# A change to a kernel

A Trainium2 kernel in raw Bass. Each change is traced through the code before it is run; then its result is given, and at the end why.

## The inputs

From the reference program:

~~~python
kernel_name = 'mk_adaln_attn_ffn_d1_seqx_r8_7aa033'
~~~

The reference program's inputs, by name, type and shape:

~~~text
x: float32 [4, 256, 128]
cond_1024: float32 [4, 128]
L0_cond_W_z: float32 [128, 128]
L0_cond_U_z: float32 [128, 128]
L0_cond_C_z: float32 [128, 128]
L0_cond_b_z: float32 [128]
L0_cond_W_r: float32 [128, 128]
L0_cond_U_r: float32 [128, 128]
L0_cond_C_r: float32 [128, 128]
L0_cond_b_r: float32 [128]
L0_cond_W: float32 [128, 128]
L0_cond_U: float32 [128, 128]
L0_cond_C: float32 [128, 128]
L0_cond_b: float32 [128]
L0_cond2_router_W: float32 [256, 8]
L0_cond2_router_bias: float32 [8]
L0_cond2_w1: float32 [128, 256]
L0_cond2_w3: float32 [128, 256]
L0_cond2_w2: float32 [256, 128]
L0_cond2_W1e: float32 [8, 128, 128]
L0_cond2_W2e: float32 [8, 128, 128]
L0_ffn_n1_w: float32 [128]
L0_ffn_n2_w: float32 [128]
L0_ffn_wq: float32 [128, 128]
L0_ffn_wk: float32 [128, 128]
L0_ffn_wv: float32 [128, 128]
L0_ffn_wo: float32 [128, 128]
L0_ffn_qn_w: float32 [8]
L0_ffn_kn_w: float32 [8]
L0_ffn_gate_w: float32 [4, 128]
L0_ffn_e0_up: float32 [256, 128]
L0_ffn_e0_down: float32 [128, 256]
L0_ffn_e1_w1: float32 [256, 128]
L0_ffn_e1_w2: float32 [256, 128]
L0_ffn_e1_down: float32 [128, 256]
L0_ffn_e2_l1: float32 [256, 128]
L0_ffn_e2_l2: float32 [256, 256]
L0_ffn_e2_l3: float32 [256, 256]
L0_ffn_e2_l4: float32 [128, 256]
L0_ffn_e3_down: float32 [128, 128]
L0_ffn_e3_up: float32 [256, 128]
L0_ffn_e3_out: float32 [128, 256]
~~~

## The kernel

This version passes the check below. Parts that the changes do not touch are left out, as marked.

~~~python
from contextlib import ExitStack
import concourse.bass as bass
from concourse import mybir
F32 = mybir.dt.float32
BF16 = mybir.dt.bfloat16
U32 = mybir.dt.uint32
ALU = mybir.AluOpType
ACT = mybir.ActivationFunctionType
X = mybir.AxisListType.X
P = 128
B, T, D = 4, 256, 128
TC = P // B
NC = T // TC
E1, E2 = 8, 4
HEADS, HD = 16, 8
G = 4
HG = HEADS // G
M_ZERO = 32
EPS = 1.1920929e-07
NEG = -1e30
FLT_MAX = 3.4028234663852886e38
REC = [("W_z", P), ("W_r", P), ("W", P), ("U_z", P), ("U_r", P), ("U", P), ("C_z", P), ("C_r", P), ("C", P)]
VEC = [("b_z", 1), ("b_r", 1), ("b", 1), ("n1", 1), ("n2", 1), ("cond", B), ("rbias", E1), ("qn", HD), ("kn", HD)]
CST = [("ident", P), ("inv", NC * TC), ("head_f", HEADS), ("head_p", HG), ("pick_t", TC), ("count8", 8),
       ("mask", (2 * NC - 1) * TC)]
MIX = [("rw_x", E1), ("rw_c", E1), ("w1", 2 * P), ("w3", 2 * P), ("w2", 2 * P), ("up", E1 * P), ("down", E1 * P)]
FFN = [("wq", P), ("wk", P), ("wv", P), ("wo", P),
# ... lines 28 to 31 left out
    at, found = 0, {}
# ... lines 33 to 36 left out
def build(nc, xT, rec, vec, cst, mix, ffn, out):
    with ExitStack() as ctx:
        def sb(name, *shape, dt=F32):
            return ctx.enter_context(nc.sbuf_tensor(name, [P, *shape], dt))
        def bank(name):
            return ctx.enter_context(nc.psum_tensor(name, [P, 512], F32))
        def sem(name):
            return ctx.enter_context(nc.semaphore(name))
# ... lines 45 to 49 left out
        def part(pack, name, lo=0, n=None):
            t, found = packs[pack]
            a, b = found[name]
            return t[:, a + lo:(b if n is None else a + lo + n)]
# ... lines 54 to 69 left out
        x1 = sb("x1", P)
        x1t = sb("x1t", P)
        sm = sb("sm", 64)
        ix1, ix2 = sb("ix1", 8, dt=U32), sb("ix2", 8, dt=U32)
        comb = sb("comb", E1)
        th_sh, s_a, s_h = sb("th_sh", 2, P), sb("s_a", 2, P), sb("s_h", 2, P)
        ge = sb("ge", E1, P)
        acc = sb("acc", P)
        x2 = sb("x2", P)
        sq = sb("sq", 2 * P)
        rs = sb("rs", 8)
        hn, hn_f = sb("hn", P), sb("hn_f", P)
        ss_h, r_h = sb("ss_h", 2 * HEADS), sb("r_h", 2 * HEADS)
        q_n, q_s, k_n = sb("q_n", P), sb("q_s", P), sb("k_n", P)
        v_n, k_f, q_f = sb("v_n", P), sb("k_f", P), sb("q_f", B, TC)
# ... lines 85 to 103 left out
        bk_r, bk_z, bk_h = bank("bk_r"), bank("bk_z"), bank("bk_h")
        b0, b1, b2, b3, b4 = (bank(f"b{i}") for i in range(5))
# ... lines 106 to 111 left out
        names = """r_acc z_acc h_acc r_act z_act h_act g_ready kept_ready new_ready h_ready run_ready left""".split()
        R = [{n: sem(f"{n}_{k}") for n in names} for k in ("even", "odd")]
        cleared = sem("cleared")
        names = """mean_ready x1_ready lg_ps nl_ready sig_e dchain dchain2 dchain3 e_ready comb_ready x1t_ps x1t_ready sh_ps sh_th sa_ready
            sh_ready up_ps ge_ready shd_ps dn_ps acc_ready x2_ready ms_ready r1_ready hn_ready hn_ps hnf_ready qk_ps v_ps
            sq_ready ssh_ready rh_ready qn_ready qs_ready kn_ready qt_ps kt_ps qm_ready qf_ready kf_ready vn_ready kc_ready vc_ready
            sc_ps nmax_ready pe_ready pt_ps pt_ready pv_ps inv_ready aom_ready ao_ps aof_ready wo_ps x3_ready
            ms2_ready r2_ready xn_ready xn_ps xnf_ready gt_ps ge_nl ge_e wts_ready hid_ps hid_ready e1_ps
            e1_th ea_ready eh_ready o_ps moe_ready base_ready x3c_ready fin_free parts_done""".split()
        S = {n: sem(n) for n in names}
# ... lines 122 to 126 left out
        def pacer(*programs):
            due = [next(p, None) for p in programs]
            def advance(step):
                for n, p in enumerate(programs):
                    while due[n] is not None and due[n] <= step:
                        due[n] = next(p, None)
            return advance
        def merge(*programs, after=None):
            advance = pacer(*programs)
            for t in range(2 * TC):
                advance((t + 1) / 2 - 0.25)
                advance((t + 1) / 2 - 0.05)
                if after:
                    after((t + 1) / 2)
        def earlier(program, steps):
            for step in program:
                yield step - steps
        LOOPS = ((2, 2 + NC // 2, NC // 2), (2 + NC // 2, NC, NC - 2))
        def begin(engine, name, go, n):
            engine.wait_ge(go, n)
            engine.sem_inc(begun[name], 1)
# ... lines 148 to 155 left out
        def chunks(engine, name, one_pass):
            def both(c, k, nk):
                begin(engine, name, cleared, c - 1)
                one_pass(c, R[k], R[1 - k], nk)
            one_pass(0, R[0], None, None)
            one_pass(1, R[1], R[0], None)
            for lo, hi, nk in LOOPS:
                with engine.Fori(lo, hi - 1, 2) as c:
                    both(c, 0, nk)
                    both(c + 1, 1, nk)
        ALL = 1e9
        WINDOW, WINDOW_BOTH, WINDOW_TAIL = 1000, 1300, 0
        def bcast(ap, axis, shape):
            return ap.unsqueeze(axis).to_broadcast(shape)
        def tile_cols(tile):
            return bass.ds(tile * P, P)
        @block.tensor
        def _(pe):
            streamed = [0]
            window = [WINDOW]
            def keep_clock(bk):
                while streamed[0] < window[0]:
                    n = min(3 * P, window[0] - streamed[0])
                    mm(bk[:, P:P + n], idle[:, 0:P], idle[:, 0:n], start=False)
                streamed[0] = 0
            def table_load():
                streamed[0] -= 3000
            def mm(o, w, r, start=True, stop=True):
                streamed[0] += o.free_size() * w.shape[0] * (4 if w.dtype == F32 else 1) // P
                return pe.matmul(o, w, r, start=start, stop=stop, skip_group_check=True)
            def transpose(o, x):
                streamed[0] += P
                return pe.transpose(o, x, ident)
# ... lines 189 to 191 left out
            def at(bk, t):
                return bk[:, t:P:TC]
            def gru(advance, c, R, before):
                streamed[0] = 0
                for t in range(TC):
                    if t == 0 and not before:
                        mm(at(bk_r, t), u_half[:, 1, :], h2[:, 0, :], start=False).then_inc(R["r_acc"], 1)
                    else:
                        last, n = (R, t) if t else (before, TC)
                        pe.wait_ge(last["kept_ready"], n)
                        mm(at(bk_r, t), u_half[:, 3, :], kept[:, t % 2, :], start=False)
                        advance(t - 0.4)
                        keep_clock(bk_r)
                        pe.wait_ge(last["new_ready"], n)
                        mm(at(bk_r, t), u_half[:, 1, :], new[:, t % 2, :], start=False).then_inc(R["r_acc"], 1)
                        pe.wait_ge(last["h_ready"], n)
                    mm(at(bk_z, t), u_half[:, 0, :], h2[:, t % 2, :], start=False).then_inc(R["z_acc"], 1)
                    if t == 0:
                        if before:
                            pe.wait_ge(before["h_act"], TC)
                        fill(2, bk_h, c)
                    enter(pe, "pe", t, c)
                    advance(t + 0.1 if t < TC - 1 else ALL)
                    leave(pe, t, before)
                    keep_clock(bk_h)
                    pe.wait_ge(R["g_ready"], t + 1)
                    mm(at(bk_h, t), u_half[:, 2, :], g_in[:, t % 2, :], start=False).then_inc(R["h_acc"], 1)
                pe.wait_ge(R["r_act"], TC)
                fill(1, bk_r, c + 1)
                pe.wait_ge(R["z_act"], TC)
                fill(0, bk_z, c + 1)
            def setup():
                yield 20.1
                pe.wait_ge(in_mix, 16)
                pe.wait_ge(cr_ready, 1)
                mm(b1[:, 0:E1], cond_rep[:, :, :], part("mix", "rw_c")).then_inc(rc_ps, 1)
            def part1(i):
                yield 0.6
                pe.wait_ge(S["x1_ready"], 1)
                mm(b0[:, 0:E1], x1[:, :], part("mix", "rw_x")).then_inc(S["lg_ps"], 1)
                transpose(b1[:, 0:P], x1[:, :]).then_inc(S["x1t_ps"], 1)
                for e in range(E1):
                    yield 1.1 + e / 2
                    if e < 2:
                        pe.wait_ge(S[("nl_ready", "x1t_ready")[e]], 1)
                    else:
                        pe.wait_ge(S["ge_ready"], e - 1)
                    mm((b0, b1)[e % 2][:, 0:P], part("mix", "up", e * P, P), x1[:, :]).then_inc(S["up_ps"], 1)
                for j, bk in enumerate((b0, b1)):
                    yield 5.1 + j
                    pe.wait_ge(S["ge_ready"], E1 - 1 + j)
                    mm(bk[:, 0:P], part("mix", "w1", j * P, P), x1[:, :])
                    yield 5.6 + j
                    mm(bk[:, P:2 * P], part("mix", "w3", j * P, P), x1[:, :]).then_inc(S["sh_ps"], 1)
                yield 7.6
                pe.wait_ge(S["sh_ready"], 2)
                mm(b0[:, 0:P], s_h[:, 0, :], part("mix", "w2", 0, P), stop=False)
                yield 8.1
                mm(b0[:, 0:P], s_h[:, 1, :], part("mix", "w2", P, P), start=False).then_inc(S["shd_ps"], 1)
                for e in range(E1):
                    yield 8.6 + e / 2
                    if e == 0:
                        pe.wait_ge(S["ge_ready"], E1)
                    else:
                        pe.wait_ge(S["acc_ready"], e)
                    mm((b1, b0)[e % 2][:, 0:P], ge[:, e, :], part("mix", "down", e * P, P)).then_inc(S["dn_ps"], 1)
                yield 14.6
                pe.wait_ge(S["hn_ready"], 1)
                transpose(b0[:, 0:P], hn[:, :]).then_inc(S["hn_ps"], 1)
                yield 15.1
                pe.wait_ge(S["hnf_ready"], 1)
                mm(b1[:, 0:P], hn_f[:, :], part("ffn", "wq"))
                mm(b1[:, P:2 * P], hn_f[:, :], part("ffn", "wk")).then_inc(S["qk_ps"], 1)
                yield 15.6
                mm(b0[:, 0:P], hn_f[:, :], part("ffn", "wv")).then_inc(S["v_ps"], 1)
                yield 20.6
                pe.wait_ge(S["vn_ready"], 1)
                pe.wait_ge(S["kn_ready"], 1)
                transpose(b0[:, 0:P], k_n[:, :]).then_inc(S["kt_ps"], 1)
                yield 21.1
                pe.wait_ge(S["qs_ready"], 1)
                transpose(b1[:, 0:P], q_s[:, :]).then_inc(S["qt_ps"], 1)
            def attention(i, nk, banks=(b2,)):
                keys = nk * TC
                ao = b4[:, :].rearrange("p (b g f) -> p b g f", b=B, g=G)
                rounds = (nk + 3) // 4
                def scores(m):
                    if m == 0:
                        pe.wait_ge(S["kc_ready"], 1)
# ... lines 281 to 304 left out
                              v_c[:, (c * G + g) * P:(c * G + g + 1) * P], start=(c == 0), stop=(c == nk - 1))
                    if c == nk - 1:
                        last.then_inc(S["pv_ps"], 1)
                lead = 1.5 * (len(banks) - 1)
                pieces = [(4.6 + 1.5 * m - lead, scores, (m,)) for m in range(2 * G)]
                for g in range(G):
                    at = 7.6 + 3 * g
                    pieces += [(at + (1.0, 2.0, 2.5, 3.0)[c // 2], values, (g, c)) for c in range(nk)]
                    pieces += [(at + (0.5, 2.0)[n], turn, (g, n)) for n in range(rounds)]
                if lead == 0:
                    pieces.append((5.6, table_load, ()))
                for at, piece, args in sorted(pieces, key=lambda p: p[0]):
                    yield round(at, 1)
                    piece(*args)
# ... lines 319 to 335 left out
                def f(name, k=0):
                    return part("ffn", name, k * P, P)
# ... lines 338 to 405 left out
            chunks(pe, "pe", one_pass)
            def busy(*levels):
                def after(step):
                    window[0] = [n for start, n in levels if step > start][-1]
                    keep_clock(bk_h)
                return after
            begin(pe, "pe", parts_go, NC)
            merge(part1(NC - 1), attention(NC - 2, NC, (b2, bk_z)), after=busy((0, 0)))
            pe.drain().then_inc(S["parts_done"], 1)
            streamed[0] = -8500
            keep_clock(bk_h)
            begin(pe, "pe", parts_go, NC + 1)
            merge(earlier(mixture((b0, b1, bk_r), apart=True), 23), attention(NC - 1, NC, (b2, bk_z)), after=busy((0, 0)))
            pe.drain().then_inc(S["parts_done"], 1)
            begin(pe, "pe", parts_go, NC + 2)
            merge(earlier(mixture(apart=True), 23), after=busy((0, 0)))
        @block.scalar
        def _(act):
            def at(bk, t):
                return bk[:, t:P:TC]
            def gru(advance, c, R, before):
                for t in range(TC):
                    act.wait_ge(R["r_acc"], t + 1)
                    act.activation(tr[:, t % 2, :], at(bk_r, t), ACT.Tanh, scale=0.5).then_inc(R["r_act"], 1)
                    act.wait_ge(R["z_acc"], t + 1)
                    act.activation(tz[:, t % 2, :], at(bk_z, t), ACT.Tanh, scale=0.5).then_inc(R["z_act"], 1)
                    enter(act, "act", t, c)
                    advance(t + 0.3 if t < TC - 1 else ALL)
                    leave(act, t, before)
                    act.wait_ge(R["h_acc"], t + 1)
                    act.activation(th[:, t % 2, :], at(bk_h, t), ACT.Tanh).then_inc(R["h_act"], 1)
                    if t < TC - 1:
                        advance(t + 0.7)
            def part1(i):
                yield 1.3
                act.wait_ge(S["base_ready"], 1)
                act.wait_ge(S["x1t_ps"], 1)
                act.copy(x1t[:, :], b1[:, 0:P]).then_inc(S["x1t_ready"], 1)
                for e in range(E1):
                    yield 1.3 + e // 2 + 0.4 * (e % 2)
                    act.wait_ge(S["up_ps"], e + 1)
                    act.activation(ge[:, e, :], (b0, b1)[e % 2][:, 0:P], ACT.Gelu).then_inc(S["ge_ready"], 1)
                for j, bk in enumerate((b0, b1)):
                    yield 5.7 + j
                    act.wait_ge(S["sh_ps"], j + 1)
                    act.activation(th_sh[:, j, :], bk[:, 0:P], ACT.Tanh, scale=0.5).then_inc(S["sh_th"], 1)
                yield 14.7
                act.wait_ge(S["hn_ps"], 1)
                act.copy(hn_f[:, :], b0[:, 0:P]).then_inc(S["hnf_ready"], 1)
                yield 15.7
                act.wait_ge(S["qk_ps"], 1)
                act.activation(sq[:, :], b1[:, 0:2 * P], ACT.Square).then_inc(S["sq_ready"], 1)
                yield 16.3
                act.wait_ge(S["v_ps"], 1)
                act.copy(v_n[:, :], b0[:, 0:P]).then_inc(S["vn_ready"], 1)
                yield 20.7
                act.wait_ge(S["kt_ps"], 1)
                act.copy(k_f[:, :], b0[:, 0:P]).then_inc(S["kf_ready"], 1)
                yield 21.3
                act.wait_ge(S["qt_ps"], 1)
                act.copy(q_f[:, :, :], b1[:, 0:P].rearrange("p (b t) -> p b t", b=B)).then_inc(S["qf_ready"], 1)
            def attention(i, nk, banks=(b2,)):
                keys = nk * TC
                rounds = (nk + 3) // 4
                yield 0.7
                act.copy(k_c[:, tile_cols(i)], k_f[:, :]).then_inc(S["kc_ready"], 1)
                def cache_v(b):
                    rows = slice(TC * b, TC * (b + 1))
                    act.copy(v_c[rows, bass.ds(i * (G * P), G * P)].rearrange("p (g b f) -> p g b f", g=G, b=B)[:, :, b, :],
                             v_n[rows, :].rearrange("p (g f) -> p g f", g=G)).then_inc(S["vc_ready"], 1)
                def exps(n):
                    g, b = n // B, n % B
                    act.wait_ge(S["nmax_ready"], n // 2 + 1)
                    if b == 0 and g >= 2:
                        act.wait_ge(S["pt_ps"], (g - 1) * rounds)
                    o = p_e[:, g % 2, :].rearrange("p (c b t) -> p c b t", b=B, t=TC)[:, 0:nk, b, :]
                    cols = slice((n % 2) * keys, (n % 2 + 1) * keys)
                    act.activation(o, banks[n // 2 % len(banks)][:, cols].rearrange("p (c t) -> p c t", t=TC), ACT.Exp,
                                   bias=nmax[:, n:n + 1],
                                   accum_out=psum_r[:, b * G + g:b * G + g + 1]).then_inc(S["pe_ready"], 1)
                def spread(g, n, m):
                    act.wait_ge(S["pt_ps"], g * rounds + n + 1)
                    if g >= 2 and n == 0 and m == 0:
                        act.wait_ge(S["pv_ps"], g - 1)
                    if 4 * n + 2 * m < nk:
                        lo = n * 512 + m * 256
                        act.copy(p_t[:, g % 2, lo:lo + 256], b3[:, m * 256:m * 256 + 256]).then_inc(S["pt_ready"], 1)
                for g in range(G + 1):
                    at = 5.3 + 3 * g
                    yield at
                    if g < G:
                        exps(4 * g)
                    if g:
                        spread(g - 1, 0, 0)
                    yield at + 0.4
                    if g < G:
                        exps(4 * g + 1)
                    if g == 0:
                        yield at + 0.7
                        cache_v(0)
                        cache_v(1)
                    else:
                        spread(g - 1, 0, 1)
                    if g < G:
                        yield at + 1.4
                        exps(4 * g + 2)
                    if g and rounds == 2:
                        yield at + 1.4
                        spread(g - 1, 1, 0)
                    if g < G:
                        yield at + 2.0
                        exps(4 * g + 3)
                    if g == 0:
                        yield at + 2.4
                        cache_v(2)
                        cache_v(3)
                    if g and rounds == 2:
                        yield at + 2.0
                        spread(g - 1, 1, 1)
                yield 21.3
                act.wait_ge(S["ao_ps"], 1)
                act.copy(ao_f[:, :], b2[:, 0:P]).then_inc(S["aof_ready"], 1)
            def mixture(banks=(b2, b3, b4), apart=False):
                ba, bb, bc = banks
                yield 23.7
                act.wait_ge(S["xn_ps"], 1)
                act.copy(xn_f[:, :], ba[:, 0:P]).then_inc(S["xnf_ready"], 1)
                def gelu(n):
                    act.wait_ge(S["hid_ps"], n + 1)
                    act.activation(gf[:, n, :], (ba, bb)[n % 2][:, 0:P], ACT.Gelu).then_inc(S["hid_ready"], 1)
                def tanh(j):
                    act.wait_ge(S["e1_ps"], j + 1)
                    act.activation(th_e[:, j, :], bc[:, 0:P], ACT.Tanh, scale=0.5).then_inc(S["e1_th"], 1)
                yield 24.3
                gelu(0)
                yield 24.7
                gelu(1)
                gelu(2)
                yield 25.3
                gelu(3)
                tanh(0)
                yield 25.7
                gelu(4)
                yield 26.3
                gelu(5)
                tanh(1)
                yield 26.7
                gelu(6)
                yield 27.3
                gelu(7)
                gelu(8)
                yield 27.7
                gelu(9)
                yield 28.3
                gelu(10)
# ... lines 561 to 565 left out
                    gru(pacer(part1(0)) if before else pacer(), c, R, before)
            chunks(act, "act", one_pass)
            begin(act, "act", parts_go, NC)
            merge(part1(NC - 1), attention(NC - 2, NC, (b2, bk_z)))
            act.drain().then_inc(S["parts_done"], 1)
            begin(act, "act", parts_go, NC + 1)
            merge(earlier(mixture((b0, b1, bk_r), apart=True), 23), attention(NC - 1, NC, (b2, bk_z)))
            act.drain().then_inc(S["parts_done"], 1)
            begin(act, "act", parts_go, NC + 2)
            merge(earlier(mixture(apart=True), 23))
        @block.vector
        def _(dve):
            def gru(advance, c, R, before):
                def add_run(t):
                    dve.wait_ge(R["h_ready"], t + 1)
                    if t >= 1:
                        dve.wait_ge(R["run_ready"], t)
                    prev = (t - 1) % TC
                    dve.tensor_tensor(run[:, :, t], run[:, :, prev], h2[:, (t + 1) % 2, :],
                                      ALU.add).then_inc(R["run_ready"], 1)
                for t in range(TC):
                    h, nxt = h2[:, t % 2, :], (t + 1) % 2
                    dve.wait_ge(R["r_act"], t + 1)
                    if t >= 1:
                        dve.wait_ge(R["h_ready"], t)
                    elif before:
                        dve.wait_ge(before["h_ready"], TC)
                    dve.scalar_tensor_tensor(g_in[:, t % 2, :], tr[:, t % 2, :], 1.0, h, ALU.add,
                                             ALU.mult).then_inc(R["g_ready"], 1)
                    enter(dve, "dve", t, c)
                    advance(t + 0.2)
                    if t >= 1:
                        add_run(t - 1)
                    dve.wait_ge(R["z_act"], t + 1)
                    dve.scalar_tensor_tensor(kept[:, nxt, :], tz[:, t % 2, :], 1.0, h, ALU.subtract,
                                             ALU.mult).then_inc(R["kept_ready"], 1)
                    advance(t + 0.4 if t < TC - 1 else ALL)
                    leave(dve, t, before)
                    dve.wait_ge(R["h_act"], t + 1)
                    dve.scalar_tensor_tensor(new[:, nxt, :], tz[:, t % 2, :], 1.0, th[:, t % 2, :], ALU.add,
                                             ALU.mult).then_inc(R["new_ready"], 1)
                    dve.wait_ge(R["new_ready"], t + 1)
                    dve.scalar_tensor_tensor(h2[:, nxt, :], kept[:, nxt, :], -0.5, new[:, nxt, :], ALU.mult,
                                             ALU.add).then_inc(R["h_ready"], 1)
                    if t < TC - 1:
                        advance(t + 0.8)
                add_run(TC - 1)
            def chained(name):
                count = [0]
                def step(ins):
                    count[0] += 1
                    ins.then_inc(S[name], 1)
                def after():
                    dve.wait_ge(S[name], count[0])
                return step, after
            count8 = part("cst", "count8")
            def setup():
                yield 15.8
                dve.wait_ge(in_ffn, 16)
                for lo, hi, w in (("wq", "wv", "n1"), ("gate", "e3_down", "n2")):
                    t, found = packs["ffn"]
                    cols = t[:, found[lo][0]:found[hi][1]]
                    dve.tensor_scalar(cols, cols, part("vec", w), None, ALU.mult).then_inc(dve_setup, 1)
                    yield 17.8
                yield 21.4
                dve.wait_ge(rc_ps, 1)
                dve.tensor_copy(route_c[:, :], b1[:, 0:E1]).then_inc(dve_setup, 1)
            def part1(i, last_run, alone=False):
# ... lines 634 to 641 left out
                yield 0.4
                dve.wait_ge(S["mean_ready"], 1)
                dve.tensor_tensor(x1[:, :], mean[:, :, :].rearrange("p b t -> p (b t)"), x_sb[:, tile_cols(i)],
                                  ALU.add).then_inc(S["x1_ready"], 1)
                nl, e1, s, sel, mx, first, mask, q = (sm[:, 8 * k:8 * k + 8] for k in range(8))
                yield 0.8
                dve.wait_ge(S["lg_ps"], 1)
                dve.scalar_tensor_tensor(nl, b0[:, 0:E1], -1.0, route_c[:, :], ALU.mult,
                                         ALU.subtract).then_inc(S["nl_ready"], 1)
                def swiglu(j, bk):
                    yield 5.8 + j
                    dve.wait_ge(S["sh_th"], j + 1)
                    dve.scalar_tensor_tensor(s_a[:, j, :], th_sh[:, j, :], 1.0, bk[:, 0:P], ALU.add,
                                             ALU.mult).then_inc(S["sa_ready"], 1)
                    yield 6.2 + j
                    dve.wait_ge(S["sa_ready"], j + 1)
                    dve.tensor_tensor(s_h[:, j, :], s_a[:, j, :], bk[:, P:2 * P], ALU.mult).then_inc(S["sh_ready"], 1)
                yield 3.2
                dve.wait_ge(S["sig_e"], 1)
                step(dve.tensor_scalar(e1, e1, 1.0, None, ALU.add))
                yield 3.4
# ... lines 663 to 680 left out
                after()
                den, ok = q[:, 0:1], q[:, 1:2]
                step(dve.scalar_tensor_tensor(sel, mask, 1.0, s, ALU.mult, ALU.mult, accum_out=den))
                yield from swiglu(0, b0)
                yield 6.2
                after()
                step(dve.tensor_scalar(ok, den, 1e-9, None, ALU.is_gt))
                step(dve.tensor_scalar(q[:, 2:3], den, 1e-9, None, ALU.add))
                yield 6.4
                after()
                step(dve.reciprocal(q[:, 3:4], q[:, 2:3]))
                step(dve.tensor_scalar(q[:, 4:5], ok, -0.5, 0.5, ALU.mult, ALU.add))
                yield from swiglu(1, b1)
                after()
                step(dve.tensor_tensor(q[:, 5:6], q[:, 3:4], ok, ALU.mult))
                yield 7.4
                step(dve.tensor_scalar(first, mask, q[:, 4:5], None, ALU.mult))
                yield 7.8
                after()
                dve.scalar_tensor_tensor(comb[:, :], sel, q[:, 5:6], first, ALU.mult,
                                         ALU.add).then_inc(S["comb_ready"], 1)
                yield 8.4
                dve.wait_ge(S["shd_ps"], 1)
                dve.tensor_scalar(acc[:, :], b0[:, 0:P], 0.5, None, ALU.mult).then_inc(S["acc_ready"], 1)
                dve.wait_ge(S["comb_ready"], 1)
                for e in range(E1):
                    yield 8.8 + e / 2
                    dve.wait_ge(S["dn_ps"], e + 1)
                    dve.wait_ge(S["acc_ready"], e + 1)
                    dve.scalar_tensor_tensor(acc[:, :], (b1, b0)[e % 2][:, 0:P], comb[:, e:e + 1], acc[:, :], ALU.mult,
                                             ALU.add).then_inc(S["acc_ready"], 1)
                yield 12.8
                dve.wait_ge(S["acc_ready"], E1 + 1)
                dve.wait_ge(S["base_ready"], 1)
                dve.tensor_scalar(x2[:, :], acc[:, :], 1.0 / 3.0, None, ALU.mult).then_inc(S["x2_ready"], 1)
                yield 13.2
                dve.wait_ge(S["x2_ready"], 1)
# ... lines 718 to 721 left out
                dve.tensor_scalar(rs[:, 1:2], rs[:, 0:1], 1.0 / D, EPS, ALU.mult, ALU.add).then_inc(S["ms_ready"], 1)
                yield 14.2
                dve.wait_ge(S["r1_ready"], 1)
                dve.tensor_scalar(hn[:, :], x2[:, :], rs[:, 2:3], None, ALU.mult).then_inc(S["hn_ready"], 1)
# ... lines 726 to 729 left out
                after()
                dve.tensor_scalar(ss_h[:, :], ss_h[:, :], 1.0 / HD, EPS, ALU.mult, ALU.add).then_inc(S["ssh_ready"], 1)
                def heads(ap):
                    return ap.rearrange("p (h d) -> p h d", d=HD)
                yield 19.8
                dve.wait_ge(S["rh_ready"], 1)
                dve.tensor_tensor(heads(k_n[:, :]), heads(b1[:, P:2 * P]), bcast(r_h[:, HEADS:], 2, [P, HEADS, HD]),
                                  ALU.mult).then_inc(S["kn_ready"], 1)
                yield 20.2
                dve.tensor_tensor(heads(q_n[:, :]), heads(b1[:, 0:P]), bcast(r_h[:, 0:HEADS], 2, [P, HEADS, HD]),
                                  ALU.mult).then_inc(S["qn_ready"], 1)
                yield 20.8
                dve.wait_ge(S["qn_ready"], 1)
                dve.tensor_tensor(q_s[:, :], q_n[:, :], qk_scale[:, :], ALU.mult).then_inc(S["qs_ready"], 1)
            def attention(i, nk, banks=(b2,), late=False):
                step, after = chained("dchain2")
                keys = nk * TC
                def take_over(at):
                    yield at[0]
                    dve.tensor_copy(x3[:, :], x2[:, :]).then_inc(S["x3c_ready"], 1)
                    yield at[1]
                    dve.tensor_tensor(base[:, :], x2[:, :], x1t[:, :], ALU.add).then_inc(S["base_ready"], 1)
                if not late:
                    yield from take_over((0.8, 1.2))
                for m in range(2 * G):
                    yield 4.8 + 1.5 * m + (0.1 if m % 2 else 0.0)
                    dve.wait_ge(S["sc_ps"], m + 1)
                    dve.tensor_reduce(nmax[:, 2 * m:2 * m + 2], banks[m % len(banks)][:, 0:2 * keys].rearrange("p (n k) -> p n k", n=2),
                                      X, ALU.max, negate=True).then_inc(S["nmax_ready"], 1)
                yield 17.2
                dve.wait_ge(S["pe_ready"], B * G)
                dve.reciprocal(inv_sum[:, :], psum_r[:, :]).then_inc(S["inv_ready"], 1)
                if late:
                    yield from take_over((18.2, 18.4))
                for h in range(HG):
                    yield (19.8, 20.2, 20.4, 20.8)[h]
                    dve.wait_ge(S["inv_ready"], 1)
                    dve.wait_ge(S["pv_ps"], G)
                    o = ao_m[:, :, :, h * HD:(h + 1) * HD].rearrange("p b g d -> p (b g) d")
                    s_ = b4[:, :].rearrange("p (n f) -> p n f", f=32)[:, :, h * HD:(h + 1) * HD]
                    dve.scalar_tensor_tensor(o, s_, part("cst", "head_p", h, 1), bcast(inv_sum[:, :], 2, [P, 16, HD]),
                                             ALU.mult, ALU.mult).then_inc(S["aom_ready"], 1)
                yield 21.8
                dve.wait_ge(S["wo_ps"], 1)
                dve.wait_ge(S["x3c_ready"], 1)
                dve.tensor_tensor(x3[:, M_ZERO:], x3[:, M_ZERO:], b3[:, M_ZERO:P], ALU.add).then_inc(S["x3_ready"], 1)
                dve.wait_ge(S["base_ready"], 1)
                dve.tensor_tensor(base[:, M_ZERO:], base[:, M_ZERO:], b3[:, M_ZERO:P], ALU.add).then_inc(S["base_ready"], 1)
                yield 22.2
                dve.wait_ge(S["x3_ready"], 1)
                step(dve.scalar_tensor_tensor(sq2[:, :], x3[:, :], 1.0, x3[:, :], ALU.mult, ALU.mult,
                                              accum_out=rs2[:, 3:4]))
                yield 22.4
                after()
                dve.tensor_scalar(rs2[:, 4:5], rs2[:, 3:4], 1.0 / D, EPS, ALU.mult, ALU.add).then_inc(S["ms2_ready"], 1)
                yield 23.4
                dve.wait_ge(S["r2_ready"], 1)
                dve.tensor_scalar(xn[:, :], x3[:, :], rs2[:, 5:6], None, ALU.mult).then_inc(S["xn_ready"], 1)
# ... lines 788 to 790 left out
                def swiglu(j, at):
                    yield at[0]
                    dve.wait_ge(S["e1_th"], j + 1)
                    dve.scalar_tensor_tensor(e_a[:, j, :], th_e[:, j, :], 1.0, bc[:, 0:P], ALU.add,
                                             ALU.mult).then_inc(S["ea_ready"], 1)
                    yield at[1]
                    dve.wait_ge(S["ea_ready"], j + 1)
                    dve.tensor_tensor(e_h[:, j, :], e_a[:, j, :], bc[:, P:2 * P], ALU.mult).then_inc(S["eh_ready"], 1)
# ... lines 799 to 883 left out
                    gru(pacer(part1(0, before, alone=True) if before else setup()), c, R, before)
            chunks(dve, "dve", one_pass)
            begin(dve, "dve", parts_go, NC)
            merge(part1(NC - 1, R[1]), attention(NC - 2, NC, (b2, bk_z)))
            dve.drain().then_inc(S["parts_done"], 1)
            begin(dve, "dve", parts_go, NC + 1)
            merge(earlier(mixture((b0, b1, bk_r), apart=True), 23), attention(NC - 1, NC, (b2, bk_z), late=True))
            dve.drain().then_inc(S["parts_done"], 1)
            begin(dve, "dve", parts_go, NC + 2)
            merge(earlier(mixture(apart=True), 23))
# ... lines 894 to 902 left out
                pool.tensor_tensor(sm[:, 8:16], e_const[:, :], sm[:, 0:8], ALU.pow).then_inc(S["sig_e"], 1)
            def part1():
                pool.wait_ge(S["ms_ready"], 1)
                pool.tensor_tensor(rs[:, 2:3], rs[:, 1:2], neg_half[:, 0:1], ALU.pow).then_inc(S["r1_ready"], 1)
                pool.wait_ge(S["ssh_ready"], 1)
                pool.tensor_tensor(r_h[:, :], ss_h[:, :], neg_half[:, :], ALU.pow).then_inc(S["rh_ready"], 1)
# ... lines 909 to 996 left out
def kernel(**inputs):
# ... lines 998 to 1002 left out
    def rows(w):
        return np.concatenate(np.split(w, w.shape[0] // P, axis=0), axis=1)
    def square(w):
        return np.concatenate([w[k * P:(k + 1) * P, j * P:(j + 1) * P] for j in range(2) for k in range(2)], axis=1)
# ... lines 1007 to 1012 left out
    mix = [a[m + "router_W"][:P], a[m + "router_W"][P:], a[m + "w1"], a[m + "w3"], rows(a[m + "w2"]),
           *a[m + "W1e"], *a[m + "W2e"]]
    ffn = [a[f + "wq"].T, a[f + "wk"].T, a[f + "wv"].T, a[f + "wo"].T,
           a[f + "gate_w"].T, a[f + "e0_up"].T, a[f + "e1_w1"].T, a[f + "e1_w2"].T, a[f + "e2_l1"].T, a[f + "e3_down"].T,
           rows(a[f + "e0_down"].T), rows(a[f + "e1_down"].T), square(a[f + "e2_l2"].T), square(a[f + "e2_l3"].T),
           rows(a[f + "e2_l4"].T), a[f + "e3_up"].T, rows(a[f + "e3_out"].T)]
# ... lines 1019 to 1023 left out
    aps = [nc.dram_tensor(n, v.shape, mb.dt.float32, kind="ExternalInput").ap() for n, v in arrays.items()]
    out = nc.dram_tensor("out", (NC, P, D), mb.dt.float32, kind="ExternalOutput").ap()
# ... lines 1026 to 1029 left out
~~~

## The check

Each version is built for the chip and then run in the instruction-level simulator with its race detector on. The run must end, and the outputs must be finite and agree with the reference within bounds. A version can fail by a data race, a semaphore race, a deadlock, NaN or inf, wrong values, a read of memory that it has not written, or a refusal by the build. The simulator fills memory that was never written with NaN and refuses most reads of bytes that still belong to an earlier tile. The race detector takes semaphore waits and drains, with what follows from them, as order. Queue order serves between TensorE's matmuls and transposes, except in the row-tile case below; on another engine it does not order a compute instruction's write after an earlier compute instruction's read, whatever the distance. It also counts as data races, when nothing orders them, two engines on one PSUM bank and 32-partition quadrant, reads included; two matmuls from different row tiles of one tiling mode into one bank and quadrant; and two Pool instructions in which different Q7 cores both read or both write the same 16 partitions, the cores being counted from each operand's start partition. A wait on an engine's compute instruction covers its earlier compute instructions. Most reads of SBUF or PSUM bytes last written under another tensor's name are refused, padding included.

## Change 1, to the kernel above

~~~diff
--- before.py
+++ after.py
@@ -113,7 +113,7 @@
         R = [{n: sem(f"{n}_{k}") for n in names} for k in ("even", "odd")]
         cleared = sem("cleared")
         names = """mean_ready x1_ready lg_ps nl_ready sig_e dchain dchain2 dchain3 e_ready comb_ready x1t_ps x1t_ready sh_ps sh_th sa_ready
-            sh_ready up_ps ge_ready shd_ps dn_ps acc_ready x2_ready ms_ready r1_ready hn_ready hn_ps hnf_ready qk_ps v_ps
+            sh_ready up_ps ge_ready shd_ps dn_ps acc_ready x2_ready ms_ready r1_ready hn_ready hn_ps hnf_ready qkv_ps
             sq_ready ssh_ready rh_ready qn_ready qs_ready kn_ready qt_ps kt_ps qm_ready qf_ready kf_ready vn_ready kc_ready vc_ready
             sc_ps nmax_ready pe_ready pt_ps pt_ready pv_ps inv_ready aom_ready ao_ps aof_ready wo_ps x3_ready
             ms2_ready r2_ready xn_ready xn_ps xnf_ready gt_ps ge_nl ge_e wts_ready hid_ps hid_ready e1_ps
@@ -141,6 +141,7 @@
         def earlier(program, steps):
             for step in program:
                 yield step - steps
+        SCORES = (b2, b1)
         LOOPS = ((2, 2 + NC // 2, NC // 2), (2 + NC // 2, NC, NC - 2))
         def begin(engine, name, go, n):
             engine.wait_ge(go, n)
@@ -229,49 +230,46 @@
                 yield 0.6
                 pe.wait_ge(S["x1_ready"], 1)
                 mm(b0[:, 0:E1], x1[:, :], part("mix", "rw_x")).then_inc(S["lg_ps"], 1)
-                transpose(b1[:, 0:P], x1[:, :]).then_inc(S["x1t_ps"], 1)
+                transpose(b0[:, P:2 * P], x1[:, :]).then_inc(S["x1t_ps"], 1)
                 for e in range(E1):
-                    yield 1.1 + e / 2
-                    if e < 2:
-                        pe.wait_ge(S[("nl_ready", "x1t_ready")[e]], 1)
+                    yield 1.6 + e / 2
+                    if e == 0:
+                        pe.wait_ge(S["nl_ready"], 1)
+                        pe.wait_ge(S["x1t_ready"], 1)
                     else:
-                        pe.wait_ge(S["ge_ready"], e - 1)
-                    mm((b0, b1)[e % 2][:, 0:P], part("mix", "up", e * P, P), x1[:, :]).then_inc(S["up_ps"], 1)
-                for j, bk in enumerate((b0, b1)):
-                    yield 5.1 + j
-                    pe.wait_ge(S["ge_ready"], E1 - 1 + j)
-                    mm(bk[:, 0:P], part("mix", "w1", j * P, P), x1[:, :])
-                    yield 5.6 + j
-                    mm(bk[:, P:2 * P], part("mix", "w3", j * P, P), x1[:, :]).then_inc(S["sh_ps"], 1)
-                yield 7.6
+                        pe.wait_ge(S["ge_ready"], e)
+                    mm(b0[:, 0:P], part("mix", "up", e * P, P), x1[:, :]).then_inc(S["up_ps"], 1)
+                for j in range(2):
+                    yield (5.6, 7.1)[j]
+                    pe.wait_ge(S[("ge_ready", "sh_ready")[j]], (E1, 1)[j])
+                    mm(b0[:, 0:P], part("mix", "w1", j * P, P), x1[:, :])
+                    mm(b0[:, P:2 * P], part("mix", "w3", j * P, P), x1[:, :]).then_inc(S["sh_ps"], 1)
+                yield 8.1
                 pe.wait_ge(S["sh_ready"], 2)
                 mm(b0[:, 0:P], s_h[:, 0, :], part("mix", "w2", 0, P), stop=False)
-                yield 8.1
                 mm(b0[:, 0:P], s_h[:, 1, :], part("mix", "w2", P, P), start=False).then_inc(S["shd_ps"], 1)
                 for e in range(E1):
                     yield 8.6 + e / 2
-                    if e == 0:
-                        pe.wait_ge(S["ge_ready"], E1)
-                    else:
-                        pe.wait_ge(S["acc_ready"], e)
-                    mm((b1, b0)[e % 2][:, 0:P], ge[:, e, :], part("mix", "down", e * P, P)).then_inc(S["dn_ps"], 1)
+                    pe.wait_ge(S["acc_ready"], e + 1)
+                    mm(b0[:, 0:P], ge[:, e, :], part("mix", "down", e * P, P)).then_inc(S["dn_ps"], 1)
                 yield 14.6
                 pe.wait_ge(S["hn_ready"], 1)
                 transpose(b0[:, 0:P], hn[:, :]).then_inc(S["hn_ps"], 1)
                 yield 15.1
                 pe.wait_ge(S["hnf_ready"], 1)
-                mm(b1[:, 0:P], hn_f[:, :], part("ffn", "wq"))
-                mm(b1[:, P:2 * P], hn_f[:, :], part("ffn", "wk")).then_inc(S["qk_ps"], 1)
-                yield 15.6
-                mm(b0[:, 0:P], hn_f[:, :], part("ffn", "wv")).then_inc(S["v_ps"], 1)
+                mm(b0[:, 0:P], hn_f[:, :], part("ffn", "wv"))
+                mm(b0[:, P:2 * P], hn_f[:, :], part("ffn", "wq"))
+                mm(b0[:, 2 * P:3 * P], hn_f[:, :], part("ffn", "wk")).then_inc(S["qkv_ps"], 1)
                 yield 20.6
                 pe.wait_ge(S["vn_ready"], 1)
                 pe.wait_ge(S["kn_ready"], 1)
+                pe.wait_ge(S["qn_ready"], 1)
                 transpose(b0[:, 0:P], k_n[:, :]).then_inc(S["kt_ps"], 1)
                 yield 21.1
                 pe.wait_ge(S["qs_ready"], 1)
-                transpose(b1[:, 0:P], q_s[:, :]).then_inc(S["qt_ps"], 1)
-            def attention(i, nk, banks=(b2,)):
+                pe.wait_ge(S["kf_ready"], 1)
+                transpose(b0[:, P:2 * P], q_s[:, :]).then_inc(S["qt_ps"], 1)
+            def attention(i, nk, banks=SCORES):
                 keys = nk * TC
                 ao = b4[:, :].rearrange("p (b g f) -> p b g f", b=B, g=G)
                 rounds = (nk + 3) // 4
@@ -305,14 +303,12 @@
                               v_c[:, (c * G + g) * P:(c * G + g + 1) * P], start=(c == 0), stop=(c == nk - 1))
                     if c == nk - 1:
                         last.then_inc(S["pv_ps"], 1)
-                lead = 1.5 * (len(banks) - 1)
-                pieces = [(4.6 + 1.5 * m - lead, scores, (m,)) for m in range(2 * G)]
+                pieces = [(6.1, table_load, ())]
                 for g in range(G):
-                    at = 7.6 + 3 * g
-                    pieces += [(at + (1.0, 2.0, 2.5, 3.0)[c // 2], values, (g, c)) for c in range(nk)]
-                    pieces += [(at + (0.5, 2.0)[n], turn, (g, n)) for n in range(rounds)]
-                if lead == 0:
-                    pieces.append((5.6, table_load, ()))
+                    at = 4.6 + 3 * g
+                    pieces += [(at, scores, (2 * g,)), (at + 1.0, scores, (2 * g + 1,))]
+                    pieces += [(at + (3.5, 4.5, 5.0, 5.5)[c // 2], values, (g, c)) for c in range(nk)]
+                    pieces += [(at + (2.5, 4.5)[n], turn, (g, n)) for n in range(rounds)]
                 for at, piece, args in sorted(pieces, key=lambda p: p[0]):
                     yield round(at, 1)
                     piece(*args)
@@ -410,12 +406,12 @@
                     keep_clock(bk_h)
                 return after
             begin(pe, "pe", parts_go, NC)
-            merge(part1(NC - 1), attention(NC - 2, NC, (b2, bk_z)), after=busy((0, 0)))
+            merge(part1(NC - 1), attention(NC - 2, NC), after=busy((0, 0)))
             pe.drain().then_inc(S["parts_done"], 1)
             streamed[0] = -8500
             keep_clock(bk_h)
             begin(pe, "pe", parts_go, NC + 1)
-            merge(earlier(mixture((b0, b1, bk_r), apart=True), 23), attention(NC - 1, NC, (b2, bk_z)), after=busy((0, 0)))
+            merge(earlier(mixture((b0, bk_z, bk_r), apart=True), 23), attention(NC - 1, NC), after=busy((0, 0)))
             pe.drain().then_inc(S["parts_done"], 1)
             begin(pe, "pe", parts_go, NC + 2)
             merge(earlier(mixture(apart=True), 23), after=busy((0, 0)))
@@ -440,31 +436,31 @@
                 yield 1.3
                 act.wait_ge(S["base_ready"], 1)
                 act.wait_ge(S["x1t_ps"], 1)
-                act.copy(x1t[:, :], b1[:, 0:P]).then_inc(S["x1t_ready"], 1)
+                act.copy(x1t[:, :], b0[:, P:2 * P]).then_inc(S["x1t_ready"], 1)
                 for e in range(E1):
-                    yield 1.3 + e // 2 + 0.4 * (e % 2)
+                    yield 1.7 + (e + 1) // 2 - 0.4 * (e % 2)
                     act.wait_ge(S["up_ps"], e + 1)
-                    act.activation(ge[:, e, :], (b0, b1)[e % 2][:, 0:P], ACT.Gelu).then_inc(S["ge_ready"], 1)
-                for j, bk in enumerate((b0, b1)):
-                    yield 5.7 + j
+                    act.activation(ge[:, e, :], b0[:, 0:P], ACT.Gelu).then_inc(S["ge_ready"], 1)
+                for j in range(2):
+                    yield 6.3 + j
                     act.wait_ge(S["sh_ps"], j + 1)
-                    act.activation(th_sh[:, j, :], bk[:, 0:P], ACT.Tanh, scale=0.5).then_inc(S["sh_th"], 1)
+                    act.activation(th_sh[:, j, :], b0[:, 0:P], ACT.Tanh, scale=0.5).then_inc(S["sh_th"], 1)
                 yield 14.7
                 act.wait_ge(S["hn_ps"], 1)
                 act.copy(hn_f[:, :], b0[:, 0:P]).then_inc(S["hnf_ready"], 1)
                 yield 15.7
-                act.wait_ge(S["qk_ps"], 1)
-                act.activation(sq[:, :], b1[:, 0:2 * P], ACT.Square).then_inc(S["sq_ready"], 1)
+                act.wait_ge(S["qkv_ps"], 1)
+                act.activation(sq[:, :], b0[:, P:3 * P], ACT.Square).then_inc(S["sq_ready"], 1)
                 yield 16.3
-                act.wait_ge(S["v_ps"], 1)
+                act.wait_ge(S["qkv_ps"], 1)
                 act.copy(v_n[:, :], b0[:, 0:P]).then_inc(S["vn_ready"], 1)
                 yield 20.7
                 act.wait_ge(S["kt_ps"], 1)
                 act.copy(k_f[:, :], b0[:, 0:P]).then_inc(S["kf_ready"], 1)
                 yield 21.3
                 act.wait_ge(S["qt_ps"], 1)
-                act.copy(q_f[:, :, :], b1[:, 0:P].rearrange("p (b t) -> p b t", b=B)).then_inc(S["qf_ready"], 1)
-            def attention(i, nk, banks=(b2,)):
+                act.copy(q_f[:, :, :], b0[:, P:2 * P].rearrange("p (b t) -> p b t", b=B)).then_inc(S["qf_ready"], 1)
+            def attention(i, nk, banks=SCORES):
                 keys = nk * TC
                 rounds = (nk + 3) // 4
                 yield 0.7
@@ -490,38 +486,14 @@
                     if 4 * n + 2 * m < nk:
                         lo = n * 512 + m * 256
                         act.copy(p_t[:, g % 2, lo:lo + 256], b3[:, m * 256:m * 256 + 256]).then_inc(S["pt_ready"], 1)
-                for g in range(G + 1):
-                    at = 5.3 + 3 * g
-                    yield at
-                    if g < G:
-                        exps(4 * g)
-                    if g:
-                        spread(g - 1, 0, 0)
-                    yield at + 0.4
-                    if g < G:
-                        exps(4 * g + 1)
-                    if g == 0:
-                        yield at + 0.7
-                        cache_v(0)
-                        cache_v(1)
-                    else:
-                        spread(g - 1, 0, 1)
-                    if g < G:
-                        yield at + 1.4
-                        exps(4 * g + 2)
-                    if g and rounds == 2:
-                        yield at + 1.4
-                        spread(g - 1, 1, 0)
-                    if g < G:
-                        yield at + 2.0
-                        exps(4 * g + 3)
-                    if g == 0:
-                        yield at + 2.4
-                        cache_v(2)
-                        cache_v(3)
-                    if g and rounds == 2:
-                        yield at + 2.0
-                        spread(g - 1, 1, 1)
+                pieces = [(1.7 + b, cache_v, (b,)) for b in range(B)]
+                for g in range(G):
+                    at = 5.7 + 3 * g
+                    pieces += [(at + k // 2, exps, (4 * g + k,)) for k in range(4)]
+                    pieces += [(at + (2.0, 2.0, 3.6, 4.0)[m], spread, (g, m // 2, m % 2)) for m in range(2 * rounds)]
+                for at, piece, args in sorted(pieces, key=lambda p: p[0]):
+                    yield round(at, 1)
+                    piece(*args)
                 yield 21.3
                 act.wait_ge(S["ao_ps"], 1)
                 act.copy(ao_f[:, :], b2[:, 0:P]).then_inc(S["aof_ready"], 1)
@@ -566,10 +538,10 @@
                     gru(pacer(part1(0)) if before else pacer(), c, R, before)
             chunks(act, "act", one_pass)
             begin(act, "act", parts_go, NC)
-            merge(part1(NC - 1), attention(NC - 2, NC, (b2, bk_z)))
+            merge(part1(NC - 1), attention(NC - 2, NC))
             act.drain().then_inc(S["parts_done"], 1)
             begin(act, "act", parts_go, NC + 1)
-            merge(earlier(mixture((b0, b1, bk_r), apart=True), 23), attention(NC - 1, NC, (b2, bk_z)))
+            merge(earlier(mixture((b0, bk_z, bk_r), apart=True), 23), attention(NC - 1, NC))
             act.drain().then_inc(S["parts_done"], 1)
             begin(act, "act", parts_go, NC + 2)
             merge(earlier(mixture(apart=True), 23))
@@ -649,11 +621,11 @@
                 dve.scalar_tensor_tensor(nl, b0[:, 0:E1], -1.0, route_c[:, :], ALU.mult,
                                          ALU.subtract).then_inc(S["nl_ready"], 1)
                 def swiglu(j, bk):
-                    yield 5.8 + j
+                    yield 6.4 + j
                     dve.wait_ge(S["sh_th"], j + 1)
                     dve.scalar_tensor_tensor(s_a[:, j, :], th_sh[:, j, :], 1.0, bk[:, 0:P], ALU.add,
                                              ALU.mult).then_inc(S["sa_ready"], 1)
-                    yield 6.2 + j
+                    yield 6.8 + j
                     dve.wait_ge(S["sa_ready"], j + 1)
                     dve.tensor_tensor(s_h[:, j, :], s_a[:, j, :], bk[:, P:2 * P], ALU.mult).then_inc(S["sh_ready"], 1)
                 yield 3.2
@@ -681,21 +653,20 @@
                 after()
                 den, ok = q[:, 0:1], q[:, 1:2]
                 step(dve.scalar_tensor_tensor(sel, mask, 1.0, s, ALU.mult, ALU.mult, accum_out=den))
-                yield from swiglu(0, b0)
-                yield 6.2
+                yield 5.8
                 after()
                 step(dve.tensor_scalar(ok, den, 1e-9, None, ALU.is_gt))
                 step(dve.tensor_scalar(q[:, 2:3], den, 1e-9, None, ALU.add))
-                yield 6.4
+                yield 6.2
                 after()
                 step(dve.reciprocal(q[:, 3:4], q[:, 2:3]))
                 step(dve.tensor_scalar(q[:, 4:5], ok, -0.5, 0.5, ALU.mult, ALU.add))
-                yield from swiglu(1, b1)
+                yield from swiglu(0, b0)
                 after()
                 step(dve.tensor_tensor(q[:, 5:6], q[:, 3:4], ok, ALU.mult))
-                yield 7.4
+                yield 7.2
                 step(dve.tensor_scalar(first, mask, q[:, 4:5], None, ALU.mult))
-                yield 7.8
+                yield from swiglu(1, b0)
                 after()
                 dve.scalar_tensor_tensor(comb[:, :], sel, q[:, 5:6], first, ALU.mult,
                                          ALU.add).then_inc(S["comb_ready"], 1)
@@ -707,7 +678,7 @@
                     yield 8.8 + e / 2
                     dve.wait_ge(S["dn_ps"], e + 1)
                     dve.wait_ge(S["acc_ready"], e + 1)
-                    dve.scalar_tensor_tensor(acc[:, :], (b1, b0)[e % 2][:, 0:P], comb[:, e:e + 1], acc[:, :], ALU.mult,
+                    dve.scalar_tensor_tensor(acc[:, :], b0[:, 0:P], comb[:, e:e + 1], acc[:, :], ALU.mult,
                                              ALU.add).then_inc(S["acc_ready"], 1)
                 yield 12.8
                 dve.wait_ge(S["acc_ready"], E1 + 1)
@@ -733,15 +704,15 @@
                     return ap.rearrange("p (h d) -> p h d", d=HD)
                 yield 19.8
                 dve.wait_ge(S["rh_ready"], 1)
-                dve.tensor_tensor(heads(k_n[:, :]), heads(b1[:, P:2 * P]), bcast(r_h[:, HEADS:], 2, [P, HEADS, HD]),
+                dve.tensor_tensor(heads(k_n[:, :]), heads(b0[:, 2 * P:3 * P]), bcast(r_h[:, HEADS:], 2, [P, HEADS, HD]),
                                   ALU.mult).then_inc(S["kn_ready"], 1)
                 yield 20.2
-                dve.tensor_tensor(heads(q_n[:, :]), heads(b1[:, 0:P]), bcast(r_h[:, 0:HEADS], 2, [P, HEADS, HD]),
+                dve.tensor_tensor(heads(q_n[:, :]), heads(b0[:, P:2 * P]), bcast(r_h[:, 0:HEADS], 2, [P, HEADS, HD]),
                                   ALU.mult).then_inc(S["qn_ready"], 1)
                 yield 20.8
                 dve.wait_ge(S["qn_ready"], 1)
                 dve.tensor_tensor(q_s[:, :], q_n[:, :], qk_scale[:, :], ALU.mult).then_inc(S["qs_ready"], 1)
-            def attention(i, nk, banks=(b2,), late=False):
+            def attention(i, nk, banks=SCORES, late=False):
                 step, after = chained("dchain2")
                 keys = nk * TC
                 def take_over(at):
@@ -752,7 +723,7 @@
                 if not late:
                     yield from take_over((0.8, 1.2))
                 for m in range(2 * G):
-                    yield 4.8 + 1.5 * m + (0.1 if m % 2 else 0.0)
+                    yield 4.8 + 3 * (m // 2) + m % 2
                     dve.wait_ge(S["sc_ps"], m + 1)
                     dve.tensor_reduce(nmax[:, 2 * m:2 * m + 2], banks[m % len(banks)][:, 0:2 * keys].rearrange("p (n k) -> p n k", n=2),
                                       X, ALU.max, negate=True).then_inc(S["nmax_ready"], 1)
@@ -884,10 +855,10 @@
                     gru(pacer(part1(0, before, alone=True) if before else setup()), c, R, before)
             chunks(dve, "dve", one_pass)
             begin(dve, "dve", parts_go, NC)
-            merge(part1(NC - 1, R[1]), attention(NC - 2, NC, (b2, bk_z)))
+            merge(part1(NC - 1, R[1]), attention(NC - 2, NC))
             dve.drain().then_inc(S["parts_done"], 1)
             begin(dve, "dve", parts_go, NC + 1)
-            merge(earlier(mixture((b0, b1, bk_r), apart=True), 23), attention(NC - 1, NC, (b2, bk_z), late=True))
+            merge(earlier(mixture((b0, bk_z, bk_r), apart=True), 23), attention(NC - 1, NC, late=True))
             dve.drain().then_inc(S["parts_done"], 1)
             begin(dve, "dve", parts_go, NC + 2)
             merge(earlier(mixture(apart=True), 23))
~~~

### Trace

1. The diff, hunk by hunk.
- Names: `qk_ps` and `v_ps` become the single `qkv_ps`.
- `SCORES = (b2, b1)` becomes the default score banks.
- PE part1: x1 transpose moves to `b0[:, P:2 * P]`; all eight ups, both shared halves, the downs, v/q/k (three column blocks) and the k and q transposes go to b0. Waits on `nl_ready`, `x1t_ready`, `ge_ready`, `sh_ready`, `acc_ready`, `qn_ready` and `kf_ready` are re-laid.
- PE attention: new step times for scores, turn, values and table_load.
- PE tail: attention loses `(b2, bk_z)`; the tail mixture takes `(b0, bk_z, bk_r)`.
- ACT part1: reads follow to b0, with new step times. ACT attention: the loop becomes sorted pieces, and cache_v moves to 1.7 and after. The ACT tail matches the PE tail.
- DVE part1: swiglu on b0 both times, downs on b0, k_n and q_n read b0. DVE attention: new reduce times. The DVE tail matches.

2. Names. PE increments `qkv_ps` once, on the wk matmul; ACT waits for 1 at Square and again at the v copy. The printed users of the old names are all replaced. PE matmuls complete in program order, so one increment on the third covers wv and wq.

3. Does x1's new place in b0 share time with the logits? PE issues:
`mm(b0[:, 0:E1], x1...).then_inc(S["lg_ps"], 1)`, then
`transpose(b0[:, P:2 * P], x1[:, :]).then_inc(S["x1t_ps"], 1)`, with no wait between.
DVE at 0.8 runs `dve.wait_ge(S["lg_ps"], 1)` and reads `b0[:, 0:E1]` into nl. `lg_ps` reaches 1 when the logits matmul completes, which says nothing about the transpose after it. DVE's read and the transpose's write are then unordered. Columns 0..7 and 128..255 differ, but b0 is [128, 512] fp32, exactly one 2 KiB bank, and both accesses cover all four quadrants. The Trainium skill says of PSUM that two engines in one bank and quadrant collide even at disjoint columns. Formerly the transpose wrote b1, so this pair is new.

4. Could another line order that pair? For the read to precede the transpose, PE would have to wait for `nl_ready` before the transpose; that wait stands at 1.6, after it. For the transpose to precede the read, DVE would need `x1t_ps` or something derived from it before nl. The printed lines from `x1_ready` to nl have only `mean_ready` and `lg_ps`. In a merged pass, DVE's `take_over` at 0.8 increments `x3c_ready` and waits for nothing; it gives no order either. The pair stays open on every pass, the first part1 included.

5. ACT's x1t copy against nl. ACT waits `base_ready` and `x1t_ps`, then reads `b0[:, P:2 * P]`. In a merged pass DVE's base write at 1.2 carries the `base_ready` increment and follows nl at 0.8; a wait on it covers DVE's earlier instructions. That pair is ordered there. For the alone pass the source of `base_ready` is left out.

6. Ups. e = 0: PE waits `nl_ready` 1 and `x1t_ready` 1, so both readers of b0 are done. e = 1 waits `ge_ready` 1, e = 4 waits 4, e = 7 waits 7: each overwrite follows the previous Gelu. Steps: PE 1.6, 2.1, 2.6 ... 5.1; ACT 1.7, 2.3, 2.7 ... 5.3. No cycle of waits forms.

7. Shared halves. j = 0 waits `ge_ready` 8; ACT tanh waits `sh_ps` 1, DVE waits `sh_th` 1 and reads b0 twice. j = 1 on PE waits `sh_ready` 1, after the second DVE read. Steps 5.6, 6.3, 6.4, 6.8, 7.1, 7.3, 7.4, 7.8, 8.1 alternate properly. w2 waits `sh_ready` 2. Down e waits `acc_ready` e + 1: 1 for e = 0 after the seed, 8 for e = 7. Each is met by the DVE read of the previous result. Closed.

8. q, k and v in one bank. After `qkv_ps`, ACT does Square on `b0[:, P:3 * P]` (`sq_ready`), then copies v from `b0[:, 0:P]` (`vn_ready`). DVE's k_n at 19.8 waits `rh_ready`, and then reads `b0[:, 2 * P:3 * P]`. `rh_ready` comes from Pool after `ssh_ready`, which DVE raises from the squares. Does this chain include the v copy? The squares need only Square, which ACT issues before the v copy, so `sq_ready` does not cover the later copy. No printed DVE line waits `vn_ready`; lines 726 to 729 are left out, but nothing in the diff adds to them. As printed this is a second ACT/DVE meeting on b0, new because v was in b0 and k in b1 before.

9. Transposes of k and q: PE waits `vn_ready`, `kn_ready`, `qn_ready`, so readers of b0 are finished; q's waits `kf_ready`. These pairs close.

10. Scores on b2 and b1. DVE's reduce waits `sc_ps`, ACT's exps wait `nmax_ready`; PE's waits inside `scores` are left out. ACT's steps 5.7 and 6.7 follow DVE's 4.8 and 5.8, and the spreads at 7.7 follow the turn at 7.1. The setup's use of b1 for route_c precedes, since nl reads route_c. cache_v at 1.7 reads v_n before part1 rewrites it at 16.3 on the same ACT queue; nothing printed adds a stall.

11. Weighing. The transpose against the nl read is met first and needs no special schedule: there is simply no order. The v copy against k_n comes second. No deadlock precedes them in the printed waits, operands are legal, and values would likely be right otherwise. The forecast is a data race as a PSUM bank conflict on b0.

Verdict before the run: it fails with a data race (chance of passing: 5 in 100).

### Result

The version failed with a data race.

~~~text
PsumBankConflict: PSUM bank conflict (core 0): DVE READ(b0) and the earlier PE WRITE(b0) both use PSUM bank 3, partitions 0-31, and nothing orders them: the earlier instruction is PE instruction #379 and engine DVE is only synchronized with PE instructions through #378.
Prior Instruction I-574 :  PE Matmult out=[dt.float32@b0_set+128:[[512, 128], [1, 128]]] in=[dt.float32@cst_sb_set:[[924, 128], [1, 128]], dt.float32@x1_set:[[128, 128], [1, 128]]] start_tensor_calc=True stop_tensor_calc=True is_transpose=True tile_size=(128, 128) tile_position=(0, 0)  update:S[x1t_ps]++1
Current Instruction I-6633 : DVE TensorScalarPtr wait:S[lg_ps]>=1 out=[dt.float32@sm_set:[[64, 128], [1, 8]]] in=[dt.float32@b0_set:[[512, 128], [1, 8]], -1, dt.float32@route_c_set:[[8, 128], [1, 8]]] op0=AluOpType.mult reverse0=False op1=AluOpType.subtract reverse1=False apply_transpose=False is_tensor_scalar_addr=False is_scalar_tensor_tensor=True is_tensor_tensor_scan=False negate_second_output=False  update:S[nl_ready]++1
~~~

## Trying a fix

Step 3 found it: PE #379 is the `x1t_ps` transpose, while DVE's `nl` read, waiting on `lg_ps`, covers only #378. Waiting `nl_ready` before the transpose also orders ACT's x1t copy after `nl`. Step 8's slip, `v_n` against `k_n`, needs DVE to wait `vn_ready`.

~~~diff
--- before.py
+++ after.py
@@ -231,4 +231,6 @@
                 pe.wait_ge(S["x1_ready"], 1)
                 mm(b0[:, 0:E1], x1[:, :], part("mix", "rw_x")).then_inc(S["lg_ps"], 1)
+                yield 1.1
+                pe.wait_ge(S["nl_ready"], 1)
                 transpose(b0[:, P:2 * P], x1[:, :]).then_inc(S["x1t_ps"], 1)
                 for e in range(E1):
@@ -705,4 +707,5 @@
                 yield 19.8
                 dve.wait_ge(S["rh_ready"], 1)
+                dve.wait_ge(S["vn_ready"], 1)
                 dve.tensor_tensor(heads(k_n[:, :]), heads(b0[:, 2 * P:3 * P]), bcast(r_h[:, HEADS:], 2, [P, HEADS, HD]),
                                   ALU.mult).then_inc(S["kn_ready"], 1)
~~~

The transpose at 1.1 follows `nl` at 0.8 and precedes ACT's copy at 1.3, so the new wait closes no cycle. `x1t_ps` then carries the order to ACT even in the alone pass. `vn_ready` is raised at 16.3, before its new wait at 19.8, and still counts once. The waits inside `scores`, `turn` and `values` are not printed; a conflict on the rearranged score banks, or a stall there, is the main remaining risk. Chance of passing: 80 in 100.

The patched version passed the check.

The run confirms that waiting `nl_ready` before the transpose removes the conflict and that no further fault shows in the check; the patched version was not run on a chip. The patch cures the fault and keeps the single-bank layout. It gives up the transpose's overlap with the `nl` read, and the `nl_ready` wait at `e == 0` is now redundant. No run tested the `vn_ready` hunk alone, so its need is not proven.

## Why change 1 failed

The deciding rule is in the check's text and the Trainium skill's PSUM page: two engines must not be in one bank and quadrant at once, even at disjoint columns. Before the change the transpose wrote `b1[:, 0:P]`, and that separate bank protected the read. The page reports a hardware error and mostly wrong data for the reader, so the results on a chip would be at risk whenever the two overlap.

The trace in hindsight. The forecast was right. Steps 3 and 4 decided it and hold.

Step 10 leans on queue order for `cache_v` before the later `v_n` write; on ACT the check does not accept that alone for a write after a read. The printed waits order the pair: the `v_n` copy waits `qkv_ps`, which PE raises only after its wait for `hnf_ready`, and that wait covers ACT's earlier `cache_v` copies. Step 10 also rests on the unseen waits in `scores`. Step 5 leaves the alone pass's `base_ready` open; in the patched version `x1t_ps` orders that pair without it.

The second suspected fault, step 8's v copy against `k_n`, was not reported by the failing run, so it stays unconfirmed. Step 8 also missed that, in the passes that run beside `gru`, DVE's waits for `h_act` before 19.8 already cover ACT's v copy at 16.3. Only the merged tail pass lacks such a wait in the printed lines, and lines 726 to 729 are left out. The patched version closes it in any case: DVE waits `vn_ready` before reading `b0[:, 2 * P:3 * P]`.

To carry over. When results are moved into one PSUM bank, check every pair of accesses by two different engines to one quadrant of it, whatever their columns. Waits must order each pair, in either direction: the reader may wait for the write, or the write for the reader, as the patch does. Two reading engines need an order too.
